# A change to a kernel

A Trainium2 kernel in Tile. Each change is traced through the code before it is run; then its result is given, and at the end why.

## The inputs

From the reference program:

~~~python
kernel_name = 'mk_adj_preln_d4_adj_128_70de87'
~~~

The reference program's inputs, by name, type and shape:

~~~text
x: float32 [64, 256, 128]
adj: float32 [64, 256, 256]
L0_gnn_Wq: float32 [128, 128]
L0_gnn_bq: float32 [128]
L0_gnn_Wk: float32 [128, 128]
L0_gnn_bk: float32 [128]
L0_gnn_Wv: float32 [128, 128]
L0_gnn_bv: float32 [128]
L0_gnn_Wo: float32 [128, 128]
L0_gnn_bo: float32 [128]
L1_gnn_W_pre: float32 [128, 128]
L1_gnn_a_snd: float32 [128]
L1_gnn_a_rec: float32 [128]
L2_gnn_W0: float32 [128, 128]
L2_gnn_a_src0: float32 [4, 32]
L2_gnn_a_dst0: float32 [4, 32]
L2_gnn_W1: float32 [128, 128]
L2_gnn_a_src1: float32 [4, 32]
L2_gnn_a_dst1: float32 [4, 32]
L3_gnn_W1: float32 [256, 128]
L3_gnn_b1: float32 [128]
L3_gnn_g1: float32 [128]
L3_gnn_be1: float32 [128]
L3_gnn_W2: float32 [256, 128]
L3_gnn_b2: float32 [128]
L3_gnn_g2: float32 [128]
L3_gnn_be2: float32 [128]
~~~

## The kernel

This version passes the check below.

~~~python
from contextlib import ExitStack
import concourse.bass as bass
import concourse.tile as tile
from concourse import mybir
from concourse.masks import make_identity
from concourse._compat import with_exitstack
F32 = mybir.dt.float32
BF16 = mybir.dt.bfloat16
AF = mybir.ActivationFunctionType
ALU = mybir.AluOpType
AX = mybir.AxisListType
P = 128
D = 128
N = 256
NB = N // P
HEADS = 8
HD = D // HEADS
K = 4
KD = D // K
I8, J16, JG = 8, 16, 16
HALF, R, GQ = 2, 4, 4
HRG = HALF * R * GQ
SEGS = HALF * R
ROW_I = 3 * J16
ROW_S = ROW_I + 3 * I8
ROWS = ROW_S + 9 * GQ
PAD = 24
LAG = 4
EPS = 1e-5
SLOPE = 0.2
BIG = 1e30
@with_exitstack
def gnn_stack_kernel(
    ctx: ExitStack,
    tc: tile.TileContext,
    x, adj, Wq, bq, Wk, bk, Wv, bv, Wo, bo, W_pre, a_snd, a_rec,
    W0, a_src0, a_dst0, W1, a_src1, a_dst1,
    L3W1, L3b1, L3g1, L3be1, L3W2, L3b2, L3g2, L3be2,
    out,
):
    nc = tc.nc
    V, S, G, T = nc.vector, nc.scalar, nc.gpsimd, nc.tensor
    NBATCH = x.shape[0]
    const = ctx.enter_context(tc.tile_pool(name="const", bufs=1))
    big = ctx.enter_context(tc.tile_pool(name="big", bufs=2))
    work = ctx.enter_context(tc.tile_pool(name="work", bufs=1))
    small = ctx.enter_context(tc.tile_pool(name="small", bufs=2))
    edge = ctx.enter_context(tc.tile_pool(name="edge", bufs=2))
    dram = ctx.enter_context(tc.tile_pool(name="dram", bufs=1, space=bass.MemoryType.DRAM))
    psum_u = ctx.enter_context(tc.tile_pool(name="psum_u", bufs=2, space=bass.MemoryType.PSUM))
    psum = ctx.enter_context(tc.tile_pool(name="psum", bufs=3, space=bass.MemoryType.PSUM))
    psum_a = ctx.enter_context(tc.tile_pool(name="psum_a", bufs=1, space=bass.MemoryType.PSUM))
    def ct(shape, name):
        return const.tile(shape, F32, tag=name, name=name)
    def pt():
        return psum.tile([P, 512], F32, tag="pt", name="pt")
    def load(src, name):
        t = ct(list(src.shape), name)
        nc.sync.dma_start(t, src)
        return t
    def load_row(src, name):
        t = ct([P, D], name)
        nc.sync.dma_start(t, src[None, :].to_broadcast([P, D]))
        return t
    def load_col(src, name):
        t = ct([P, 1], name)
        nc.sync.dma_start(t, src[:, None])
        return t
    ident = ct([P, P], "ident")
    make_identity(nc, ident)
    ones = ct([P, N], "ones")
    V.memset(ones, 1.0)
    m_half = ct([P, NB], "m_half")
    V.memset(m_half, -0.5)
    eps_c = ct([P, 1], "eps")
    V.memset(eps_c, EPS)
    def load_t(src, name):
        raw = work.tile([P, P], F32, tag="wraw", name="wraw", bufs=2)
        nc.sync.dma_start(raw, src)
        p = pt()
        T.transpose(p[:, :P], raw, ident)
        t = ct([P, P], name)
        V.tensor_copy(t, p[:, :P])
        return t
    wq_t, wk_t, wv_t, wo_t = load_t(Wq, "wq"), load_t(Wk, "wk"), load_t(Wv, "wv"), load_t(Wo, "wo")
    bq_c, bk_c = load_col(bq, "bq"), load_col(bk, "bk")
    bv_r, bo_r = load_row(bv, "bv"), load_row(bo, "bo")
    wpre = load(W_pre, "wpre")
    arec = load_col(a_rec, "arec")
    asnd_c = load_col(a_snd, "asnd_c")
    asnd = ct([P, P], "asnd")
    V.tensor_copy(asnd, asnd_c.to_broadcast([P, P]))
    head_rows = ct([P, HEADS], "head_rows")
    V.memset(head_rows, 1.0)
    G.affine_select(out=head_rows, in_=head_rows, compare_op=ALU.is_ge, fill=0.0,
                    base=0, pattern=[[-HD, HEADS]], channel_multiplier=1)
    G.affine_select(out=head_rows, in_=head_rows, compare_op=ALU.is_ge, fill=0.0,
                    base=HD - 1, pattern=[[HD, HEADS]], channel_multiplier=-1)
    parity = ct([P, 2], "parity")
    for j in range(2):
        V.tensor_reduce(parity[:, j:j + 1], head_rows[:, j::2], axis=AX.X, op=ALU.add)
    eye = work.tile([P, NB, N], F32, tag="mask", name="eye")
    V.memset(eye, 0.0)
    for nb in range(NB):
        V.tensor_copy(eye[:, nb, nb * P:(nb + 1) * P], ident)
    neg_eye = ct([P, NB, N], "neg_eye")
    V.tensor_scalar(neg_eye, eye, -1.0, None, op0=ALU.mult)
    low_eye = ct([P, NB, N], "low_eye")
    V.tensor_scalar(low_eye, eye, -3e38, None, op0=ALU.mult)
    def load_heads(a, name):
        t = ct([P, K], name)
        V.memset(t, 0.0)
        for k in range(K):
            nc.sync.dma_start(t[k * KD:(k + 1) * KD, k:k + 1], a[k, :][:, None])
        return t
    def gat_weights(W, a_src, a_dst, n):
        dst = load_heads(a_dst, f"dst{n}")
        dst_b = ct([P, K, P], f"dstb{n}")
        V.tensor_copy(dst_b, dst[:, :, None].to_broadcast([P, K, P]))
        return load(W, f"w{n}"), load_heads(a_src, f"src{n}"), dst_b
    gat0 = gat_weights(W0, a_src0, a_dst0, 0)
    gat1 = gat_weights(W1, a_src1, a_dst1, 1)
    w1a, w1b = load(L3W1[0:D, :], "w1a"), load(L3W1[D:2 * D, :], "w1b")
    w2a, w2b = load(L3W2[0:D, :], "w2a"), load(L3W2[D:2 * D, :], "w2b")
    b1_r, g1_r, be1_r = load_row(L3b1, "b1"), load_row(L3g1, "g1"), load_row(L3be1, "be1")
    b2_r, g2_r, be2_r = load_row(L3b2, "b2"), load_row(L3g2, "g2"), load_row(L3be2, "be2")
    def rows(r):
        return r[:, None, :].to_broadcast([P, NB, D])
    def stats(t):
        st = small.tile([P, NB, 6], F32, tag="st", name="st")
        mv = small.tile([P, NB, 2], F32, tag="mv", name="mv", bufs=4)
        for nb in range(NB):
            V.bn_stats(st[:, nb, :], t[:, nb, :])
            V.bn_aggr(mv[:, nb, :], st[:, nb, :])
        return mv
    def normalised(t, o):
        mv = stats(t)
        yield
        rs = small.tile([P, NB], F32, tag="rs", name="rs")
        V.tensor_scalar(rs, mv[:, :, 1], EPS, None, op0=ALU.add)
        G.tensor_tensor(rs, rs, m_half, op=ALU.pow)
        yield
        yield
        for nb in range(NB):
            V.tensor_scalar(o[:, nb, :], t[:, nb, :], mv[:, nb, 0:1], rs[:, nb:nb + 1],
                            op0=ALU.subtract, op1=ALU.mult)
        yield
    def transposed(t, o, func=AF.Copy):
        p = pt()
        for nb in range(NB):
            T.transpose(p[:, nb * P:(nb + 1) * P], t[:, nb, :], ident)
        yield
        S.activation(o, p[:, :N], func)
        yield
    def ln_relu_t(t, o=None):
        xn = work.tile([P, NB, D], F32, tag="xn", name="xn")
        yield from normalised(t, xn)
        if o is None:
            o = work.tile([P, N], F32, tag="hT", name="hT")
        yield from transposed(xn, o, AF.Relu)
        return o
    def mm(o, lhsT, rhs, start=True, stop=True):
        return T.matmul(o, lhsT=lhsT, rhs=rhs, start=start, stop=stop)
    def tokens(hT, w):
        p = pt().rearrange("p (a d) -> p a d", a=4)[:, :NB, :]
        for nb in range(NB):
            mm(p[:, nb, :], hT[:, nb * P:(nb + 1) * P], w)
        return p
    def shifted_exp(e):
        mx = small.tile([P, 8], F32, tag="mx", name="mx")
        V.tensor_reduce(mx, e, axis=AX.X, op=ALU.max)
        yield
        V.tensor_tensor(e, e, mx[:, :, None].to_broadcast([P, 8, N]), op=ALU.subtract)
        yield
        S.activation(e, e, AF.Exp)
        yield
    def rows_to_columns(e):
        eT = big.tile([P, NB, 8, P], F32, tag="eT", name="eT", bufs=1)
        for mb in range(NB):
            for h in range(0, 8, 4):
                p = pt()
                for j in range(4):
                    T.transpose(p[:, j * P:(j + 1) * P], e[:, h + j, mb * P:(mb + 1) * P], ident)
                yield
                S.activation(eT[:, mb, h:h + 4, :].rearrange("p a b -> p (a b)"), p, AF.Copy)
                yield
        return eT
    def weighted_sums(eT, values, width):
        pc = pt()[:, :8 * width].rearrange("p (h d) -> p h d", h=8)
        for h in range(8):
            for mb in range(NB):
                mm(pc[:, h, :], eT[:, mb, h, :], values(h, mb), start=mb == 0, stop=mb == NB - 1)
            if h % 2:
                yield
        return pc
    def mha(hT, ad, xt):
        qT = work.tile([P, N], F32, tag="qT", name="qT")
        kT = work.tile([P, N], F32, tag="kT", name="kT")
        p = pt()
        mm(p[:, :N], wq_t, hT)
        mm(p[:, N:], wk_t, hT)
        pv = tokens(hT, wv_t)
        mask = work.tile([P, NB, N], F32, tag="mask", name="mask")
        V.tensor_scalar(mask, ad, 0.0, -BIG, op0=ALU.is_equal, op1=ALU.mult)
        yield
        V.tensor_scalar(qT, p[:, :N], bq_c, HD ** -0.5, op0=ALU.add, op1=ALU.mult)
        S.activation(kT, p[:, N:], AF.Identity, bias=bk_c)
        va = work.tile([P, NB, HEADS, HD + 1], F32, tag="va", name="va")
        V.memset(va[:, :, :, HD:HD + 1], 1.0)
        for nb in range(NB):
            V.tensor_tensor(va[:, nb, :, :HD], pv[:, nb, :].rearrange("p (h d) -> p h d", h=HEADS),
                            bv_r.rearrange("p (h d) -> p h d", h=HEADS), op=ALU.add)
        yield
        kh = work.tile([P, 2, N], F32, tag="kh", name="kh")
        for j in range(2):
            V.tensor_scalar(kh[:, j, :], kT, parity[:, j:j + 1], None, op0=ALU.mult)
        yield
        cx = work.tile([P, NB, D], F32, tag="cx", name="cx")
        for nb in range(NB):
            e = big.tile([P, 8, N], F32, tag="e", name="e")
            for h in range(0, HEADS, 2):
                ps = pt()
                rs = slice(h * HD, (h + 2) * HD)
                mm(ps, qT[rs, nb * P:(nb + 1) * P], kh[rs].rearrange("p a b -> p (a b)"))
                yield
                V.tensor_tensor(e[:, h:h + 2, :], ps.rearrange("p (a b) -> p a b", a=2),
                                mask[:, nb:nb + 1, :].to_broadcast([P, 2, N]), op=ALU.add)
                yield
            yield from shifted_exp(e)
            z = small.tile([P, 8], F32, tag="z", name="z")
            V.tensor_reduce(z, e, axis=AX.X, op=ALU.add)
            V.tensor_tensor(e, e, ad[:, nb:nb + 1, :].to_broadcast([P, 8, N]), op=ALU.mult)
            yield
            eT = yield from rows_to_columns(e)
            pc = yield from weighted_sums(eT, lambda h, mb: va[:, mb, h, :], HD + 1)
            V.scalar_tensor_tensor(z, z, 1e-8, pc[:, :, HD], op0=ALU.mult, op1=ALU.add)
            V.reciprocal(z, z)
            V.tensor_tensor(cx[:, nb, :].rearrange("p (h d) -> p h d", h=HEADS), pc[:, :, :HD],
                            z[:, :, None].to_broadcast([P, HEADS, HD]), op=ALU.mult)
            yield
        cT = work.tile([P, N], F32, tag="cT", name="cT")
        yield from transposed(cx, cT)
        po = tokens(cT, wo_t)
        V.tensor_tensor(xt, xt, rows(bo_r), op=ALU.add)
        yield
        V.tensor_tensor(xt, xt, po, op=ALU.add)
        yield
    def attention(hT, adT, xt):
        gT = work.tile([P, N], F32, tag="gT", name="gT")
        p = pt()
        mm(p[:, :N], wpre, hT)
        mk = work.tile([P, NB, N], F32, tag="mk", name="mk")
        V.tensor_tensor(mk, adT, neg_eye, op=ALU.is_gt)
        off = work.tile([P, NB, N], F32, tag="mask", name="off")
        V.tensor_scalar(off, mk, 1.0, BIG, op0=ALU.subtract, op1=ALU.mult)
        yield
        S.activation(gT, p[:, :N], AF.Copy)
        yield
        pe = pt()
        mm(pe[:, :N], asnd, gT)
        for nb in range(NB):
            mm(pe[:, N + nb:N + nb + 1], gT[:, nb * P:(nb + 1) * P], arec)
        yield
        er = small.tile([P, NB], F32, tag="er", name="er")
        V.tensor_copy(er, pe[:, N:N + NB])
        lo = work.tile([P, NB, N], F32, tag="lo", name="lo")
        for nb in range(NB):
            V.tensor_scalar(lo[:, nb, :], pe[:, :N], er[:, nb:nb + 1], None, op0=ALU.add)
        yield
        V.scalar_tensor_tensor(lo, lo, SLOPE, lo, op0=ALU.mult, op1=ALU.max)
        V.tensor_tensor(lo, lo, off, op=ALU.add)
        yield
        mx = small.tile([P, NB], F32, tag="mx1", name="mx1")
        z = small.tile([P, NB], F32, tag="z1", name="z1")
        V.tensor_reduce(mx, lo, axis=AX.X, op=ALU.max)
        V.tensor_tensor(lo, lo, mx[:, :, None].to_broadcast([P, NB, N]), op=ALU.subtract)
        yield
        S.activation(lo, lo, AF.Exp)
        ph = tokens(hT, wpre)
        yield
        V.tensor_reduce(z, lo, axis=AX.X, op=ALU.add)
        V.reciprocal(z, z)
        V.tensor_tensor(lo, lo, mk, op=ALU.mult)
        gs = work.tile([P, NB, D], F32, tag="gs", name="gs")
        V.tensor_tensor(gs, ph, z[:, :, None].to_broadcast([P, NB, D]), op=ALU.mult)
        yield
        po = pt().rearrange("p (a d) -> p a d", a=4)[:, :NB, :]
        for sb in range(NB):
            for rb in range(NB):
                mm(po[:, sb, :], lo[:, rb, sb * P:(sb + 1) * P], gs[:, rb, :], start=rb == 0, stop=rb == NB - 1)
        yield
        V.tensor_tensor(xt, xt, po, op=ALU.add)
        yield
    def gat(hT, off, weights):
        W, src, dst_b = weights
        wT = work.tile([P, N], F32, tag="wT", name="wT")
        p = pt()
        mm(p[:, :N], W, hT)
        pw = tokens(hT, W)
        yield
        S.activation(wT, p[:, :N], AF.Copy)
        wa = work.tile([P, NB, K, KD + 1], F32, tag="wa", name="wa")
        V.memset(wa[:, :, :, KD:KD + 1], 1.0)
        for nb in range(NB):
            V.tensor_copy(wa[:, nb, :, :KD], pw[:, nb, :].rearrange("p (k d) -> p k d", k=K))
        yield
        pq = pt()
        for nb in range(NB):
            mm(pq[:, nb * K:(nb + 1) * K], wT[:, nb * P:(nb + 1) * P], src)
        yield
        sc = small.tile([P, NB * K], F32, tag="sc", name="sc")
        V.tensor_copy(sc, pq[:, :NB * K])
        e = big.tile([P, 8, N], F32, tag="eg", name="eg", bufs=1)
        for k in range(0, K, 2):
            ps = pt().rearrange("p (a b) -> p a b", a=2)
            for j in range(2):
                mm(ps[:, j, :], dst_b[:, k + j, :], wT)
            yield
            for nb in range(NB):
                V.tensor_tensor(e[:, nb * K + k:nb * K + k + 2, :], ps,
                                sc[:, nb * K + k:nb * K + k + 2, None].to_broadcast([P, 2, N]), op=ALU.add)
            yield
        V.scalar_tensor_tensor(e, e, SLOPE, e, op0=ALU.mult, op1=ALU.max)
        yield
        for nb in range(NB):
            V.tensor_tensor(e[:, nb * K:(nb + 1) * K, :], e[:, nb * K:(nb + 1) * K, :],
                            off[:, nb:nb + 1, :].to_broadcast([P, K, N]), op=ALU.add)
            yield
        yield from shifted_exp(e)
        eT = yield from rows_to_columns(e)
        pc = yield from weighted_sums(eT, lambda h, jb: wa[:, jb, h % K, :], KD + 1)
        z = small.tile([P, 8], F32, tag="z", name="zg")
        V.reciprocal(z, pc[:, :, KD])
        o = work.tile([P, NB, D], F32, tag="o", name="o")
        V.tensor_tensor(o.rearrange("p b (k d) -> p (b k) d", k=K), pc[:, :, :KD],
                        z[:, :, None].to_broadcast([P, 8, KD]), op=ALU.mult)
        ex = work.tile([P, NB, D], F32, tag="ex", name="ex")
        V.tensor_scalar(ex, o, 0.0, None, op0=ALU.min)
        yield
        S.activation(ex, ex, AF.Exp)
        yield
        V.tensor_scalar(ex, ex, 1.0, None, op0=ALU.subtract)
        V.scalar_tensor_tensor(o, o, 0.0, ex, op0=ALU.max, op1=ALU.add)
        yield
        return o
    def pair(shape, name, pool=const, dtype=F32):
        return [pool.tile(shape, dtype, tag=f"{name}{u}", name=f"{name}{u}") for u in range(2)]
    x1_, x2_, ad_, adT_ = (pair([P, NB, D], "x1"), pair([P, NB, D], "x2"),
                           pair([P, NB, N], "ad"), pair([P, NB, N], "adT"))
    hT3_, ag_ = pair([P, N], "hT3"), pair([P, HALF, D], "ag")
    adP_, rs_ = pair([P, HRG, JG], "adP"), pair([P, HRG, JG], "rsP")
    aj_d, bi_d = pair([3, N, D], "aj_d", dram, BF16), pair([3, N, D], "bi_d", dram, BF16)
    sd_d, var_d = pair([3, HRG * JG, P], "sd_d", dram, BF16), pair([N, N], "var_d", dram)
    mov_ = pair([P, JG, GQ, D], "mov", dtype=BF16)
    stat_ = pair([P, JG, P], "stat", dtype=BF16)
    ident_b = const.tile([P, P], BF16, tag="ident_b", name="ident_b")
    V.tensor_copy(ident_b, ident)
    rows16b = const.tile([J16, P], BF16, tag="rows16b", name="rows16b")
    V.tensor_copy(rows16b.rearrange("j (i k) -> j i k", i=I8), ident_b[0:J16, None, 0:J16].to_broadcast([J16, I8, J16]))
    rows8 = work.tile([I8, P], F32, tag="wraw", name="rows8", bufs=2)
    V.memset(rows8, 1.0)
    G.affine_select(out=rows8, in_=rows8, compare_op=ALU.is_ge, fill=0.0,
                    base=0, pattern=[[1, P]], channel_multiplier=-J16)
    G.affine_select(out=rows8, in_=rows8, compare_op=ALU.is_ge, fill=0.0,
                    base=J16 - 1, pattern=[[-1, P]], channel_multiplier=J16)
    rows8b = const.tile([I8, P], BF16, tag="rows8b", name="rows8b")
    V.tensor_copy(rows8b, rows8)
    def split3(src, parts, rest, eng):
        eng.tensor_copy(parts[0], src)
        eng.tensor_tensor(rest, src, parts[0], op=ALU.subtract)
        eng.tensor_copy(parts[1], rest)
        eng.tensor_tensor(rest, rest, parts[1], op=ALU.subtract)
        eng.tensor_copy(parts[2], rest)
    be3 = const.tile([P, 3, D], BF16, tag="be3", name="be3")
    be_rest = work.tile([P, D], F32, tag="wraw", name="be_rest", bufs=2)
    split3(be1_r, [be3[:, t, :] for t in range(3)], be_rest, V)
    be_d = dram.tile([3, D], BF16, tag="be_d", name="be_d")
    nc.sync.dma_start(be_d[None], be3[0:1])
    for mov, stat in zip(mov_, stat_):
        V.memset(mov, 0.0)
        for s in range(3):
            nc.sync.dma_start(stat[s * J16:(s + 1) * J16], rows16b[:, None, :].to_broadcast([J16, JG, P]))
            nc.sync.dma_start(stat[ROW_I + s * I8:ROW_I + (s + 1) * I8], rows8b[:, None, :].to_broadcast([I8, JG, P]))
            for g in range(GQ):
                row = ROW_S + (s * GQ + g) * 3
                nc.sync.dma_start(mov[row:row + 3, :, g, :], be_d[:, None, :].to_broadcast([3, JG, D]))
    wd_ = pair([P, PAD + GQ * JG * 32], "wd")
    for t in wd_:
        G.memset(t, 0.0)
    def by_pairs(dst, src):
        for k in range(I8):
            nc.sync.dma_start(dst[k * J16:(k + 1) * J16],
                              src[k * HRG:(k + 1) * HRG, :].rearrange("h (j g) -> j h g", g=JG))
    def first(b, u):
        xt, ad, adT = x1_[u], ad_[u], adT_[u]
        nc.sync.dma_start(xt, x[b].rearrange("(a p) d -> p a d", p=P))
        nc.sync.dma_start(ad, adj[b].rearrange("(a p) m -> p a m", p=P))
        yield
        p = pt()
        for nb in range(NB):
            for mb in range(NB):
                T.transpose(p[:, mb * N + nb * P:mb * N + (nb + 1) * P], ad[:, nb, mb * P:(mb + 1) * P], ident)
        S.activation(adT.rearrange("p a n -> p (a n)"), p, AF.Copy)
        hT = yield from ln_relu_t(xt)
        yield from mha(hT, ad, xt)
        hT = yield from ln_relu_t(xt)
        yield from attention(hT, adT, xt)
    def second(b, u):
        xt, ad, x2, hT3, rs = x1_[u], ad_[u], x2_[u], hT3_[u], rs_[u]
        by_pairs(adP_[u], adj[b])
        off = work.tile([P, NB, N], F32, tag="off", name="off2")
        V.tensor_tensor(off, ad, low_eye, op=ALU.is_gt)
        V.tensor_scalar(off, off, 1.0, BIG, op0=ALU.subtract, op1=ALU.mult)
        yield
        hT = yield from ln_relu_t(xt, work.tile([P, N], F32, tag="hT2", name="hT2"))
        g1 = yield from gat(hT, off, gat0)
        g1T = work.tile([P, N], F32, tag="hT2", name="g1T")
        yield from transposed(g1, g1T)
        g2 = yield from gat(g1T, off, gat1)
        V.tensor_tensor(x2, xt, g2, op=ALU.add)
        yield from ln_relu_t(x2, hT3)
        cen = []
        for w, bias in ((w1a, None), (w1b, b1_r)):
            pm = tokens(hT3, w)
            yield
            m = work.tile([P, NB, D], F32, tag="m", name="m", bufs=2)
            if bias is None:
                V.tensor_copy(m, pm)
            else:
                V.tensor_tensor(m, pm, rows(bias), op=ALU.add)
            mv = stats(m)
            for nb in range(NB):
                V.tensor_scalar(m[:, nb, :], m[:, nb, :], mv[:, nb, 0:1], None, op0=ALU.subtract)
            cen.append(m)
            yield
        cj, ci = cen
        rest = work.tile([P, NB, D], F32, tag="xn", name="rest")
        for c, dst in ((cj, aj_d[u]), (ci, bi_d[u])):
            sc = work.tile([P, NB, D], F32, tag="scl", name="scl")
            V.tensor_tensor(sc, c, rows(g1_r), op=ALU.mult)
            parts = work.tile([P, 3, NB, D], BF16, tag="parts", name="parts", bufs=2)
            split3(sc, [parts[:, s] for s in range(3)], rest, G)
            for s in range(3):
                nc.sync.dma_start(dst[s].rearrange("(a p) d -> p a d", p=P), parts[:, s])
            yield
        cjT = work.tile([P, N], F32, tag="cjT", name="cjT")
        ciT = work.tile([P, N], F32, tag="ciT", name="ciT")
        yield from transposed(cj, cjT)
        yield from transposed(ci, ciT)
        sj = work.tile([P, N], F32, tag="sj", name="sj")
        si = work.tile([P, N], F32, tag="si", name="si")
        S.activation(sj, cjT, AF.Square)
        S.activation(si, ciT, AF.Square)
        V.tensor_scalar(ciT, ciT, 2.0, None, op0=ALU.mult)
        yield
        pg = pt().rearrange("p (a n) -> p a n", a=NB)
        for ib in range(NB):
            cols = slice(ib * P, (ib + 1) * P)
            mm(pg[:, ib, :], ones[:, :P], sj, stop=False)
            mm(pg[:, ib, :], si[:, cols], ones, start=False, stop=False)
            mm(pg[:, ib, :], ciT[:, cols], cjT, start=False)
        yield
        vr = work.tile([P, NB, N], F32, tag="vr", name="vr")
        V.tensor_scalar(vr, pg, 1.0 / D, 0.0, op0=ALU.mult, op1=ALU.max)
        nc.sync.dma_start(var_d[u].rearrange("(a p) n -> p a n", p=P), vr)
        vp = work.tile([P, HRG, JG], F32, tag="vp", name="vp")
        by_pairs(vp, var_d[u])
        yield
        vpf, rsf = vp.rearrange("p a b -> p (a b)"), rs.rearrange("p a b -> p (a b)")
        S.activation(vpf, vpf, AF.Sqrt, bias=eps_c)
        V.reciprocal(rsf, vpf)
        sd3 = work.tile([P, 3, HRG * JG], BF16, tag="sd3", name="sd3")
        sd_rest = work.tile([P, HRG * JG], F32, tag="off", name="sd_rest")
        split3(vpf, [sd3[:, s] for s in range(3)], sd_rest, G)
        yield
        sdT = work.tile([P, 3, HRG * JG], BF16, tag="sdT", name="sdT")
        for s in range(3):
            p = psum.tile([P, 512], BF16, tag="pt", name="ptb")
            for k in range(4):
                T.transpose(p[:, k * P:(k + 1) * P], sd3[:, s, k * P:(k + 1) * P], ident_b)
            yield
            S.activation(sdT[:, s, :], p, AF.Copy)
            nc.sync.dma_start(sd_d[u][s].rearrange("(k q) p -> q k p", q=P),
                              sdT[:, s, :].rearrange("q (k p) -> q k p", k=4))
            yield
    def load_segment(u, hr):
        mov, stat = mov_[hr % 2], stat_[hr % 2]
        for s in range(3):
            if hr < 2:
                nc.sync.dma_start(mov[s * J16:(s + 1) * J16],
                                  aj_d[u][s].rearrange("(j k) d -> j k d", k=JG)[:, :, None, :]
                                  .to_broadcast([J16, JG, GQ, D]))
            row = ROW_I + s * I8
            nc.sync.dma_start(mov[row:row + I8].rearrange("i k g d -> i k (g d)"),
                              bi_d[u][s].rearrange("(i h) d -> i (h d)", i=I8)
                              [:, None, hr * GQ * D:(hr + 1) * GQ * D].to_broadcast([I8, JG, GQ * D]))
            row = ROW_S + s * GQ * 3
            src = sd_d[u][s].rearrange("(a g k) p -> a g (k p)", g=GQ, k=JG)[hr]
            nc.sync.dma_start(stat[row:row + GQ * 3].rearrange("r k p -> r (k p)"),
                              src[:, None, :].to_broadcast([GQ, 3, JG * P]))
    def edges(b, u, last=False):
        rs, adP = rs_[u], adP_[u]
        agg = psum_a.tile([P, HALF, D], F32, tag="agg", name="agg")
        steps = SEGS * JG // 2
        msgs = {}
        def columns(hr):
            G.tensor_tensor(wd_[hr % 2][:, PAD:].rearrange("p (n c) -> p n c", c=32)[:, :, :I8],
                            adP[:, hr * GQ:(hr + 1) * GQ, :].rearrange("p g k -> p (g k)")[:, :, None]
                            .to_broadcast([P, GQ * JG, I8]),
                            head_rows[:, None, :].to_broadcast([P, GQ * JG, I8]), op=ALU.mult)
        def arguments(t):
            hr, k = divmod(t, JG // 2)
            up = psum_u.tile([P, 2, GQ, D], F32, tag="up", name="up")
            for q in range(2):
                mm(up[:, q], stat_[hr % 2][0:ROWS, 2 * k + q, :], mov_[hr % 2][0:ROWS, 2 * k + q])
            if t % 2 == 0:
                msgs[t // 2] = edge.tile([P, 2, 2, GQ, D], F32, tag="ms", name="ms", bufs=3)
            ms = msgs[t // 2]
            scale = rs[:, hr * GQ:(hr + 1) * GQ, 2 * k:2 * k + 2].rearrange("p g q -> p q g")
            V.tensor_tensor(ms[:, t % 2], up, scale[:, :, :, None].to_broadcast([P, 2, GQ, D]), op=ALU.mult)
            if t % 2:
                S.activation(ms.rearrange("p a b c d -> p (a b c d)"), ms.rearrange("p a b c d -> p (a b c d)"), AF.Gelu)
        def reduce(t):
            hr, k = divmod(t, JG // 2)
            half, r = divmod(hr, R)
            for q in range(2):
                for g in range(GQ):
                    c = PAD + (g * JG + 2 * k + q) * 32 - I8 * r
                    mm(agg[g * 32:(g + 1) * 32, half, :], wd_[hr % 2][:, c:c + 32], msgs[t // 2][:, t % 2, q, g, :],
                       start=r == 0 and k == 0 and q == 0, stop=r == R - 1 and k == JG // 2 - 1 and q == 1)
        columns(0)
        load_segment(u, 1)
        yield
        for t in range(steps + LAG):
            if t < steps:
                nxt = t // (JG // 2) + 1
                if t % (JG // 2) == JG // 4 and nxt < SEGS:
                    columns(nxt)
                if t % (JG // 2) == 0 and 2 <= nxt < SEGS:
                    load_segment(u, nxt)
                if t == (SEGS - 1) * (JG // 2) and not last:
                    load_segment(1 - u, 0)
                arguments(t)
            if t >= LAG:
                reduce(t - LAG)
            yield
        S.activation(ag_[u], agg, AF.Copy)
        yield
    def third(b, u):
        xt, hT3, ag = x2_[u], hT3_[u], ag_[u]
        yield
        aT = work.tile([P, N], F32, tag="aT", name="aT")
        p = pt()
        for h in range(HALF):
            T.transpose(p[:, h * P:(h + 1) * P], ag[:, h, :], ident)
        yield
        for h in range(HALF):
            S.activation(aT.rearrange("p (i h r g) -> p h g r i", i=I8, h=HALF, r=R)[:, h],
                         p[:, h * P:(h + 1) * P].rearrange("p (g r i) -> p g r i", g=GQ, r=R), AF.Copy)
        yield
        pu = pt().rearrange("p (a d) -> p a d", a=4)[:, :NB, :]
        for nb in range(NB):
            ns = slice(nb * P, (nb + 1) * P)
            mm(pu[:, nb, :], hT3[:, ns], w2a, stop=False)
            mm(pu[:, nb, :], aT[:, ns], w2b, start=False)
        yield
        uu = work.tile([P, NB, D], F32, tag="uu", name="uu")
        V.tensor_tensor(uu, pu, rows(b2_r), op=ALU.add)
        un = work.tile([P, NB, D], F32, tag="un", name="un")
        yield from normalised(uu, un)
        V.tensor_tensor(un, un, rows(g2_r), op=ALU.mult)
        V.tensor_tensor(un, un, rows(be2_r), op=ALU.add)
        V.tensor_tensor(un, un, xt, op=ALU.add)
        nc.sync.dma_start(out[b].rearrange("(a p) d -> p a d", p=P), un)
    def run(steps):
        n = 0
        for _ in steps:
            n += 1
        return n
    def together(main, n_main, others):
        done = [0] * len(others)
        for i in range(n_main):
            next(main, None)
            for k, (gen, n, lo, hi) in enumerate(others):
                while i >= lo and done[k] * (hi - lo) < (i + 1 - lo) * n and done[k] <= n:
                    next(gen, None)
                    done[k] += 1
        run(main)
        for gen, *_ in others:
            run(gen)
    assert NBATCH % 2 == 0 and NBATCH >= 6
    n_steps = SEGS * JG // 2 + LAG
    n_first = run(first(0, 0))
    gen = second(0, 0)
    n_second = run(gen)
    run(first(1, 1))
    load_segment(0, 0)
    def body(b, u, before=True, one=True, two=True):
        others = []
        if before:
            others.append((third(b - 1, 1 - u), 8, 2, 14))
        if one:
            others.append((second(b + 1, 1 - u), n_second, 0, (SEGS - 2) * JG // 2))
        if two:
            others.append((first(b + 2, u), n_first, 0, SEGS * JG // 2))
        together(edges(b, u, last=not one), n_steps, others)
    body(0, 0, before=False)
    body(1, 1)
    with tc.For_i(2, NBATCH - 2, 2) as i:
        for u in range(2):
            body(i + u, u)
    body(NBATCH - 2, 0, two=False)
    body(NBATCH - 1, 1, one=False, two=False)
    run(third(NBATCH - 1, 1))
_INS = ['x', 'adj', 'L0_gnn_Wq', 'L0_gnn_bq', 'L0_gnn_Wk', 'L0_gnn_bk', 'L0_gnn_Wv', 'L0_gnn_bv',
        'L0_gnn_Wo', 'L0_gnn_bo', 'L1_gnn_W_pre', 'L1_gnn_a_snd', 'L1_gnn_a_rec',
        'L2_gnn_W0', 'L2_gnn_a_src0', 'L2_gnn_a_dst0', 'L2_gnn_W1', 'L2_gnn_a_src1', 'L2_gnn_a_dst1',
        'L3_gnn_W1', 'L3_gnn_b1', 'L3_gnn_g1', 'L3_gnn_be1', 'L3_gnn_W2', 'L3_gnn_b2', 'L3_gnn_g2',
        'L3_gnn_be2']
def kernel(**inputs):
    import numpy as _np
    import concourse.bacc as _bacc
    import concourse.tile as _tile
    from concourse import mybir as _mybir
    from concourse.bass_utils import run_bass_kernel_spmd as _run
    nc = _bacc.Bacc("TRN2", target_bir_lowering=False, num_devices=1)
    arrays, args = {}, []
    for name in _INS:
        a = _np.ascontiguousarray(inputs[name])
        arrays[f"in_{name}_dram"] = a
        args.append(nc.dram_tensor(f"in_{name}_dram", a.shape, _mybir.dt.from_np(a.dtype), kind="ExternalInput").ap())
    shape = tuple(inputs["x"].shape)
    args.append(nc.dram_tensor("out_0_dram", shape, _mybir.dt.float32, kind="ExternalOutput").ap())
    with _tile.TileContext(nc) as tc:
        gnn_stack_kernel(tc, *args)
    r = _run(nc, [arrays], core_ids=[0])
    return r.results[0]["out_0_dram"]
~~~

## The check

Each version is built for the chip and then run in the instruction-level simulator with its race detector on. The run must end, and the outputs must be finite and agree with the reference within bounds. A version can fail by a data race, a semaphore race, a deadlock, NaN or inf, wrong values, a read of memory that it has not written, or a refusal by the build. The simulator fills memory that was never written with NaN and refuses most reads of bytes that still belong to an earlier tile. Tile gives a tile its slot at its first write; tiles of one tag take their slots in the order in which the code first writes them, while other ready work may be reordered; a deadlock over slots is found when the kernel is built.

## Change 1, to the kernel above

~~~diff
--- before.py
+++ after.py
@@ -15,6 +15,7 @@
 NB = N // P
 HEADS = 8
 HD = D // HEADS
+RG, HG = 4, HEADS // 4
 K = 4
 KD = D // K
 I8, J16, JG = 8, 16, 16
@@ -68,6 +69,8 @@
         return t
     ident = ct([P, P], "ident")
     make_identity(nc, ident)
+    ident_b = const.tile([P, P], BF16, tag="ident_b", name="ident_b")
+    V.tensor_copy(ident_b, ident)
     ones = ct([P, N], "ones")
     V.memset(ones, 1.0)
     m_half = ct([P, NB], "m_half")
@@ -79,11 +82,33 @@
         nc.sync.dma_start(raw, src)
         p = pt()
         T.transpose(p[:, :P], raw, ident)
-        t = ct([P, P], name)
+        t = ct([P, P], name) if name else work.tile([P, P], F32, tag="wraw", name="wraw_t", bufs=2)
         V.tensor_copy(t, p[:, :P])
         return t
-    wq_t, wk_t, wv_t, wo_t = load_t(Wq, "wq"), load_t(Wk, "wk"), load_t(Wv, "wv"), load_t(Wo, "wo")
-    bq_c, bk_c = load_col(bq, "bq"), load_col(bk, "bk")
+    def by_heads(src, bias, first, name):
+        p = load_t(src, None)
+        t = ct([P, HG, RG * 32], name)
+        V.memset(t, 0.0)
+        V.tensor_copy(t.rearrange("p a (r c) -> p (a r) c", c=32)[:, :, 1:1 + HD],
+                      p.rearrange("p (h d) -> p h d", d=HD))
+        c = ct([P, HG], name + "_b")
+        V.memset(c, 0.0)
+        for h in range(HEADS):
+            a, r = divmod(h, RG)
+            V.memset(c[32 * r:32 * r + 1, a:a + 1], first)
+            nc.sync.dma_start(c[32 * r + 1:32 * r + 1 + HD, a:a + 1], bias[h * HD:(h + 1) * HD][:, None])
+        return t, c
+    wq_p, bq_p = by_heads(Wq, bq, 0.0, "wq")
+    wk_p, bk_p = by_heads(Wk, bk, -1.0, "wk")
+    wv_t, wo_t = load_t(Wv, "wv"), load_t(Wo, "wo")
+    va = ct([P, NB, HEADS, 32], "va")
+    V.memset(va, 0.0)
+    V.memset(va[:, :, :, 0:1], 1.0)
+    tiny = ct([P, 32], "tiny")
+    V.memset(tiny, 0.0)
+    V.memset(tiny[:, 0:1], 1e-8)
+    mx_p = ct([P, NB, HG, RG, 32], "mx_p")
+    V.memset(mx_p, 0.0)
     bv_r, bo_r = load_row(bv, "bv"), load_row(bo, "bo")
     wpre = load(W_pre, "wpre")
     arec = load_col(a_rec, "arec")
@@ -96,9 +121,6 @@
                     base=0, pattern=[[-HD, HEADS]], channel_multiplier=1)
     G.affine_select(out=head_rows, in_=head_rows, compare_op=ALU.is_ge, fill=0.0,
                     base=HD - 1, pattern=[[HD, HEADS]], channel_multiplier=-1)
-    parity = ct([P, 2], "parity")
-    for j in range(2):
-        V.tensor_reduce(parity[:, j:j + 1], head_rows[:, j::2], axis=AX.X, op=ALU.add)
     eye = work.tile([P, NB, N], F32, tag="mask", name="eye")
     V.memset(eye, 0.0)
     for nb in range(NB):
@@ -193,51 +215,79 @@
             if h % 2:
                 yield
         return pc
-    def mha(hT, ad, xt):
-        qT = work.tile([P, N], F32, tag="qT", name="qT")
-        kT = work.tile([P, N], F32, tag="kT", name="kT")
-        p = pt()
-        mm(p[:, :N], wq_t, hT)
-        mm(p[:, N:], wk_t, hT)
+    def mha(hT, ad, adT, xt):
+        p = pt().rearrange("p (a n) -> p a n", a=HG)
+        pk = pt().rearrange("p (a n) -> p a n", a=HG)
+        for a in range(HG):
+            mm(p[:, a], wq_p[:, a], hT)
+            mm(pk[:, a], wk_p[:, a], hT)
         pv = tokens(hT, wv_t)
-        mask = work.tile([P, NB, N], F32, tag="mask", name="mask")
-        V.tensor_scalar(mask, ad, 0.0, -BIG, op0=ALU.is_equal, op1=ALU.mult)
-        yield
-        V.tensor_scalar(qT, p[:, :N], bq_c, HD ** -0.5, op0=ALU.add, op1=ALU.mult)
-        S.activation(kT, p[:, N:], AF.Identity, bias=bk_c)
-        va = work.tile([P, NB, HEADS, HD + 1], F32, tag="va", name="va")
-        V.memset(va[:, :, :, HD:HD + 1], 1.0)
-        for nb in range(NB):
-            V.tensor_tensor(va[:, nb, :, :HD], pv[:, nb, :].rearrange("p (h d) -> p h d", h=HEADS),
+        mask, maskT = (work.tile([P, NB, N], BF16, tag=t, name=t) for t in ("mask0", "maskT0"))
+        G.tensor_scalar(mask, ad, 0.0, -BIG, op0=ALU.is_equal, op1=ALU.mult)
+        G.tensor_scalar(maskT, adT, 0.0, -BIG, op0=ALU.is_equal, op1=ALU.mult)
+        yield
+        qT = work.tile([P, HG, N], F32, tag="qT", name="qT")
+        kT = work.tile([P, HG, N], F32, tag="kT", name="kT")
+        for a in range(HG):
+            V.tensor_scalar(qT[:, a], p[:, a], bq_p[:, a:a + 1], HD ** -0.5, op0=ALU.add, op1=ALU.mult)
+            S.activation(kT[:, a], pk[:, a], AF.Identity, bias=bk_p[:, a:a + 1])
+        for nb in range(NB):
+            V.tensor_tensor(va[:, nb, :, 1:1 + HD], pv[:, nb, :].rearrange("p (h d) -> p h d", h=HEADS),
                             bv_r.rearrange("p (h d) -> p h d", h=HEADS), op=ALU.add)
         yield
-        kh = work.tile([P, 2, N], F32, tag="kh", name="kh")
-        for j in range(2):
-            V.tensor_scalar(kh[:, j, :], kT, parity[:, j:j + 1], None, op0=ALU.mult)
-        yield
+        def scores(m, left, right, nb, r):
+            p = pt().rearrange("p (a n) -> p a n", a=HG)
+            rows_r = slice(32 * r, 32 * (r + 1))
+            mm(p, ident_b, m[:, nb:nb + 1, :].to_broadcast([P, HG, N]), stop=False)
+            for a in range(HG):
+                mm(p[:, a], left[rows_r, a, nb * P:(nb + 1) * P], right[rows_r, a, :], start=False)
+            return p
+        for nb in range(NB):
+            for r in range(RG):
+                ps = scores(mask, qT, kT, nb, r)
+                yield
+                V.tensor_reduce(mx_p[:, nb, :, r, 0], ps, axis=AX.X, op=ALU.max)
+                yield
+        pm = pt().rearrange("p (a n) -> p a n", a=HG)
+        for nb in range(NB):
+            for a in range(HG):
+                T.transpose(pm[:, a, nb * P:(nb + 1) * P], mx_p[:, nb, a].rearrange("p r c -> p (r c)"), ident)
+        yield
+        V.tensor_tensor(qT, qT, pm, op=ALU.add)
+        yield
+        pc = pt().rearrange("p (a n) -> p a n", a=HG)
+        for nb in range(NB):
+            e, em = (big.tile([P, RG, HG, N], F32, tag=t, name=t, bufs=1) for t in ("e", "eT"))
+            for r in range(RG):
+                ps = scores(maskT, kT, qT, nb, r)
+                yield
+                S.activation(e[:, r], ps, AF.Exp)
+                yield
+                G.tensor_tensor(em[:, r], e[:, r], adT[:, nb:nb + 1, :].to_broadcast([P, HG, N]), op=ALU.mult)
+                yield
+            for a in range(HG):
+                for r in range(RG):
+                    mm(pc[32 * r:32 * (r + 1), a, :], tiny, e[:, r, a, :], start=nb == 0, stop=False)
+                for r in range(RG):
+                    mm(pc[32 * r:32 * (r + 1), a, :], va[:, nb, a * RG + r, :], em[:, r, a, :],
+                       start=False, stop=nb == NB - 1)
+                yield
+        cn = work.tile([P, HG, N], F32, tag="cn", name="cn")
+        S.activation(cn, pc, AF.Copy)
+        yield
+        pn = pt().rearrange("p (b h c) -> p b h c", b=NB, h=HEADS)
+        for nb in range(NB):
+            for a in range(HG):
+                T.transpose(pn[:, nb, a * RG:(a + 1) * RG].rearrange("p h c -> p (h c)"),
+                            cn[:, a, nb * P:(nb + 1) * P], ident)
+        yield
+        z = small.tile([P, NB, HEADS], F32, tag="z", name="z")
+        V.reciprocal(z, pn[:, :, :, 0])
         cx = work.tile([P, NB, D], F32, tag="cx", name="cx")
         for nb in range(NB):
-            e = big.tile([P, 8, N], F32, tag="e", name="e")
-            for h in range(0, HEADS, 2):
-                ps = pt()
-                rs = slice(h * HD, (h + 2) * HD)
-                mm(ps, qT[rs, nb * P:(nb + 1) * P], kh[rs].rearrange("p a b -> p (a b)"))
-                yield
-                V.tensor_tensor(e[:, h:h + 2, :], ps.rearrange("p (a b) -> p a b", a=2),
-                                mask[:, nb:nb + 1, :].to_broadcast([P, 2, N]), op=ALU.add)
-                yield
-            yield from shifted_exp(e)
-            z = small.tile([P, 8], F32, tag="z", name="z")
-            V.tensor_reduce(z, e, axis=AX.X, op=ALU.add)
-            V.tensor_tensor(e, e, ad[:, nb:nb + 1, :].to_broadcast([P, 8, N]), op=ALU.mult)
-            yield
-            eT = yield from rows_to_columns(e)
-            pc = yield from weighted_sums(eT, lambda h, mb: va[:, mb, h, :], HD + 1)
-            V.scalar_tensor_tensor(z, z, 1e-8, pc[:, :, HD], op0=ALU.mult, op1=ALU.add)
-            V.reciprocal(z, z)
-            V.tensor_tensor(cx[:, nb, :].rearrange("p (h d) -> p h d", h=HEADS), pc[:, :, :HD],
-                            z[:, :, None].to_broadcast([P, HEADS, HD]), op=ALU.mult)
-            yield
+            V.tensor_tensor(cx[:, nb].rearrange("p (h d) -> p h d", h=HEADS), pn[:, nb, :, 1:1 + HD],
+                            z[:, nb, :, None].to_broadcast([P, HEADS, HD]), op=ALU.mult)
+        yield
         cT = work.tile([P, N], F32, tag="cT", name="cT")
         yield from transposed(cx, cT)
         po = tokens(cT, wo_t)
@@ -353,8 +403,6 @@
     sd_d, var_d = pair([3, HRG * JG, P], "sd_d", dram, BF16), pair([N, N], "var_d", dram)
     mov_ = pair([P, JG, GQ, D], "mov", dtype=BF16)
     stat_ = pair([P, JG, P], "stat", dtype=BF16)
-    ident_b = const.tile([P, P], BF16, tag="ident_b", name="ident_b")
-    V.tensor_copy(ident_b, ident)
     rows16b = const.tile([J16, P], BF16, tag="rows16b", name="rows16b")
     V.tensor_copy(rows16b.rearrange("j (i k) -> j i k", i=I8), ident_b[0:J16, None, 0:J16].to_broadcast([J16, I8, J16]))
     rows8 = work.tile([I8, P], F32, tag="wraw", name="rows8", bufs=2)
@@ -402,7 +450,7 @@
                 T.transpose(p[:, mb * N + nb * P:mb * N + (nb + 1) * P], ad[:, nb, mb * P:(mb + 1) * P], ident)
         S.activation(adT.rearrange("p a n -> p (a n)"), p, AF.Copy)
         hT = yield from ln_relu_t(xt)
-        yield from mha(hT, ad, xt)
+        yield from mha(hT, ad, adT, xt)
         hT = yield from ln_relu_t(xt)
         yield from attention(hT, adT, xt)
     def second(b, u):
~~~

### Trace

1. The diff, hunk by hunk.
- `RG, HG = 4, HEADS // 4`: RG 4, HG 2.
- `ident_b` moves earlier.
- `load_t` gains a nameless path on tag "wraw". `by_heads` builds `wq_p`, `wk_p` [128,2,128] and bias columns. `va`, `tiny`, `mx_p` become constants; `parity` goes.
- `mha` is rewritten: bf16 `mask`/`maskT`, `scores` on tag "pt", row maxima in `mx_p`, a long-lived `pc` on tag "pt", `e` and `em` in pool `big` on tags "e" and "eT" with `bufs=1`.
- The caller passes `adT`.

2. Are the new setup operands written before they are read? `by_heads` zeroes `t` and `c`, then fills columns 1..16 of each 32-column group, and `c` at row 32r and rows 32r+1..32r+16. The compute memsets start at 0, 32, 64 and 96; the DMAs carry the odd starts. `load_t(src, None)` writes `wraw_t` on the two-slot tag "wraw" after `raw`; `raw` is released by the transpose, and `wraw_t` by the copy into `t`. `va` and `mx_p` are zeroed in full. `ident_b` is written before `mha`. All these bytes have a writer.

3. Are the operands legal? `G.tensor_scalar` and `G.tensor_tensor` in `mha` touch only SBUF (`ad`, `adT`, `mask`, `maskT`, `e`, `em`), so GpSimd never meets PSUM. `scores` slices both operands at partition 32r, and outputs into `pc` start at 32r. A score tile is 2·256·4 = 2048 bytes, one bank, and its first matmul writes 512 columns. SBUF shrinks by 8 KiB from `e` losing a buffer and by about 3 KiB from `kh` and the old `va`, against additions of about 9 KiB. No refusal appears.

4. Does `pc` accumulate correctly? It is [128,2,256] fp32, one bank. At nb=0, a=0 the `tiny` matmuls start each quadrant, and `va` matmuls add. At nb=0, a=1 the `tiny` matmul again has `start=nb == 0`, true. The Trainium skill's PSUM page says that a first-flag matmul clears the written bits of the whole 2 KiB bank on the quadrants written, not only its own columns. The bits of the a=0 columns are therefore cleared. At nb=1, a=0, `tiny` comes with `start=False`, finds clear bits and overwrites. The nb=0 contribution of heads 0..3 is lost: wrong values on the chip.

5. Can the slots deadlock before that? Tag "eT" in `big` has one slot. Its users are `em` in `mha` and `eT` in `rows_to_columns`, which `gat` still calls. Tag "pt" has three slots. `together` interleaves `second(b+1)` and `first(b+2)`, so code order must be counted.

6. Yields of `first`: 1, then 6 for the layer norm, then `mha`: 2 + 16 + 2 + 2·(12+2) + 3 + 2 + 2 = 55, then 6, then 10 in `attention`. `n_first` = 78. With `mha` starting in call 8, nb=0 gives:
- `ps` r=0 in call 28, `em` first written in call 30.
- `ps` r=1 in call 31, r=2 in call 34, r=3 in call 37.
- `em` r=3 in call 39, the `pc` matmuls in calls 40 and 41.

7. Yields of `second`: 1, 6, `gat` 28 (13 before `rows_to_columns`, 8 in it, 4 in `weighted_sums`, 3 after), 2, `gat` 28, then 6+4+2+4+1+1+1+1+6. `n_second` = 91. In the first `gat`, `rows_to_columns` begins at call 21 and `weighted_sums` ends at call 32. In the second:
- p0 transposes in call 51, its copy into `eT` in call 52.
- p1 in 53, p2 in 55, p3 in 57, each copied one call later; `weighted_sums` in 59..62.

8. Steps in `together`. Call c of `first` falls at step floor((c−1)·64/78), and of `second` at floor((c−1)·48/91); `second` goes before `first` within a step.
- The first `gat`'s `eT`: steps 11 to 16, before `em` appears at step 23. No overlap there.
- `em` of nb=0: first write at step 23, `ps` r=2 at 27, `ps` r=3 at floor(29.54)=29, last read at step 32.
- The second `gat`: p0 and first `eT` write at step 26, p1 at 27, p2 at 28, p3 at floor(29.54)=29, ahead of `ps` r=3 in the same step.

The second `gat`'s `eT` thus asks for the single "eT" slot while `em` of nb=0 is unfinished.

9. Does that resolve? The order of first writes on tag "pt" is p0, p1, `ps` r=2, p2, p3, `ps` r=3, then the `gat` sums and `pc`. The copies of p0, p1 and p2 all write `eT`, so they wait for `em` to be released. `ps` r=2 is released by its Exp into `e`, which needs nothing more, and p2 takes that slot. Now p0, p1 and p2 hold all three slots.

p3 needs a fourth and must be written before `ps` r=3. `em` is released only after its r=3 quarter, made from `e[:, 3]`, made from `ps` r=3, and after the `pc` matmuls. The ring is closed: `ps` r=3 behind p3, p3 behind p0..p2, these behind `eT`, `eT` behind `em`, `em` behind `ps` r=3. Other ready work cannot break it, since tiles of one tag keep their code order.

10. Would the same count condemn the version before? Its `mha` has 57 yields and `n_first` is 80. Its nb=0 `eT` is written from call 24 (step 18) and last read in call 34, at floor(33·64/80)=26. The second `gat`'s p0 and `eT` come at step 26 with the old `pc` already in its slot, so the remaining matmuls need no new slot and the ring does not close. Its nb=1 window starts at step 38, after the second `gat` is done with `eT` at step 32. The old alignment escapes; the new one does not.

11. Weighing. `body(0, 0, before=False)` already runs both generators with these counts, so the ring is met when the kernel is built, on any schedule that keeps tag order. The lost `pc` sums of step 4 would give wrong values on the chip, but only in a run that the build would not allow. The forecast is a deadlock over slots, with wrong values as the second fault.

Verdict before the run: it deadlocks (chance of passing: 2 in 100).

### Result

The version deadlocked.

~~~text
DeadlockException: Deadlock detected!
Tile wa_2756 (needed by I-2757, InstMemset from kernel.py::353) is waiting for a slot of tag 'wa' (without tag= or offset=, a tile's tag is its name) of pool 'work' (bufs=1); all of that tag's slots are held by wa_1646.
Tile eT_1778 (needed by I-1784, InstActivation from kernel.py::207) is waiting for a slot of tag 'eT' (without tag= or offset=, a tile's tag is its name) of pool 'big' (bufs=1); all of that tag's slots are held by eT_1701.
Tile pt_1844 (needed by I-1845, InstMatmult from kernel.py::205) is waiting for a slot of tag 'pt' (without tag= or offset=, a tile's tag is its name) of pool 'psum' (bufs=3); all of that tag's slots are held by pt_1779, pt_1799, pt_1823.
If the tiles on a line above must be live at the same time, raise bufs= for their tag or give some of them another tag.
  line 682, in kernel: with _tile.TileContext(nc) as tc:
~~~

## Trying a fix

Step 9 found the ring: eT_1778 waits on eT_1701, which is `em`, while pt_1844 waits on pt_1779, pt_1799 and pt_1823, p3 behind p0 to p2. `em` needs its own tag, cut per `r` for space; the cleared sums of step 4 need one opening matmul per quadrant.

~~~diff
--- before.py
+++ after.py
@@ -258,19 +258,16 @@
         pc = pt().rearrange("p (a n) -> p a n", a=HG)
         for nb in range(NB):
-            e, em = (big.tile([P, RG, HG, N], F32, tag=t, name=t, bufs=1) for t in ("e", "eT"))
             for r in range(RG):
+                e, em = (big.tile([P, HG, N], F32, tag=t, name=t, bufs=2) for t in ("e", "em"))
                 ps = scores(maskT, kT, qT, nb, r)
                 yield
-                S.activation(e[:, r], ps, AF.Exp)
-                yield
-                G.tensor_tensor(em[:, r], e[:, r], adT[:, nb:nb + 1, :].to_broadcast([P, HG, N]), op=ALU.mult)
-                yield
-            for a in range(HG):
-                for r in range(RG):
-                    mm(pc[32 * r:32 * (r + 1), a, :], tiny, e[:, r, a, :], start=nb == 0, stop=False)
-                for r in range(RG):
-                    mm(pc[32 * r:32 * (r + 1), a, :], va[:, nb, a * RG + r, :], em[:, r, a, :],
+                S.activation(e, ps, AF.Exp)
+                yield
+                G.tensor_tensor(em, e, adT[:, nb:nb + 1, :].to_broadcast([P, HG, N]), op=ALU.mult)
+                yield
+                mm(pc[32 * r:32 * (r + 1)], tiny, e, start=nb == 0, stop=False)
+                for a in range(HG):
+                    mm(pc[32 * r:32 * (r + 1), a, :], va[:, nb, a * RG + r, :], em[:, a, :],
                        start=False, stop=nb == NB - 1)
-                yield
         cn = work.tile([P, HG, N], F32, tag="cn", name="cn")
         S.activation(cn, pc, AF.Copy)
~~~

Tag "eT" now belongs to `gat` alone, so p0 to p2 can drain; only `pc` stays long in "pt", leaving two slots. `n_first` becomes 74, and the "xn" windows still do not cross. Two 2 KiB slots each for `e` and `em` keep the space total. One 512-column `tiny` matmul opens each quadrant before the `va` sums. The main risk is a fault in the rewritten `mha` that the failed build hid. Chance of passing: 82 in 100.

The patched version stopped with an error in the simulator.

~~~text
RuntimeError: I-380: start=False matmul into pt_377 outside an open accumulation group in that PSUM bank (none started, already stopped, or the data belongs to another group): missing start=True?
~~~

### A second try, on top of the first

The first fault is gone: the build ends, and an accumulation fault that it hid now shows. I-380 is a `start=False` matmul into pt_377. Counting on from pt_377, it is likely the third matmul of the first `scores` call. There `ident_b` opens one group over 512 columns, `a` = 0 adds with the default `stop=True` and closes it, and `a` = 1 comes with `start=False` after the close. The line of change 1 is `right[rows_r, a, :], start=False)`. The repair must let only the last `a` stop. The `va` matmuls have the same slip, carried over by the first try: at `nb` = 1 the one with `a` = 0 stops the quadrant's group before `a` = 1 adds.

~~~diff
--- before.py
+++ after.py
@@ -241,5 +241,5 @@
             mm(p, ident_b, m[:, nb:nb + 1, :].to_broadcast([P, HG, N]), stop=False)
             for a in range(HG):
-                mm(p[:, a], left[rows_r, a, nb * P:(nb + 1) * P], right[rows_r, a, :], start=False)
+                mm(p[:, a], left[rows_r, a, nb * P:(nb + 1) * P], right[rows_r, a, :], start=False, stop=a == HG - 1)
             return p
         for nb in range(NB):
@@ -269,5 +269,5 @@
                 for a in range(HG):
                     mm(pc[32 * r:32 * (r + 1), a, :], va[:, nb, a * RG + r, :], em[:, a, :],
-                       start=False, stop=nb == NB - 1)
+                       start=False, stop=nb == NB - 1 and a == HG - 1)
         cn = work.tile([P, HG, N], F32, tag="cn", name="cn")
         S.activation(cn, pc, AF.Copy)
~~~

Each score tile now has one opening matmul and one stop, on `a` = 1, and each quadrant of `pc` stops once, after its last `va` matmul. Quadrants of one bank with separate groups already occur in `agg`. The risk is that a stop on half the columns leaves the other half counted as open when it is read, though the close after `a` = 0 reached `a` = 1's columns too, which speaks against that. Slots and space do not change. Chance of passing: 82 in 100.

The patched version passed the check.

The run confirms the patched version, which was not run on a chip. The first patch cures the ring and gives up having four `em` quarters live. The last changes only stop flags, which on trn2 only quiets the check. "only `pc` stays long" is false: `weighted_sums` holds a `pt` tile over four yields. No other place needs mending.

## Why change 1 failed

The rule for the ring, from the message and the check's description, is that a tile waits for its tag's slot and tiles of a tag keep code order. Before the change `mha` also used tag `eT`, through `rows_to_columns`, but the `pc` of nb=0 had its slot (step 24) before the second `gat` asked for `eT` (step 26). Only matmuls remained.

The second fault has its own rule, from the simulator's message: in the check, a `start=False` matmul of this kernel needs an open accumulation group in its PSUM bank. A stop on half the columns closes the group for the other half too. In the old `mha` each score tile was one matmul with both defaults, so nothing followed a stop. The Trainium skill's PSUM page gives the last-matmul flag no observable effect, so on trn2 this fault concerns the check.

On a chip. The build stops while the instructions are being ordered, so no program exists and nothing reaches a chip.

The trace in hindsight. Steps 8 and 9 decided it: the recounted totals 78, 91, 57 and 80 and the call positions hold, and the message shows the ring.

Step 3 is false where it says "additions of about 9 KiB": `wq_p`/`wk_p` 1, `va` 2, `tiny` 0.125, `mx_p` 2, masks 2, `qT`/`kT` 2 and `cn` 2 make about 11.1 KiB, almost equal to the 11.06 KiB freed.

Step 4's lost `pc` sums were not run. The patched version does not have them: one `tiny` matmul opens each quadrant over all 512 columns. Step 11 is false in the check where it gives "wrong values as the second fault": the first run of the simulator stopped with an error, likely already in `scores`, whose lines the first try left as they were, so a run would not get as far as the sums of step 4. The trace did not follow the default `stop=True` there.

To carry over. When a rewritten coroutine puts a tile on a tag that an interleaved coroutine also uses, and all slots of that tag can be held at once, count both sides' yields. Check whether the holder still needs new slots of a shared tag that the waiter's tiles fill. Where one matmul opens a group over several column blocks, the check wants only the last block's last matmul to stop it.
